# A change to a kernel

A Trainium2 kernel in raw Bass. Each change is traced through the code before it is run; then its result is given, and at the end why.

## The inputs

From the reference program:

~~~python
kernel_name = 'mk_decoder_preln_d2_seqx_r4_43e170'
~~~

The reference program's inputs, by name, type and shape:

~~~text
x: float32 [16, 112, 256]
ctx_1024: float32 [16, 375, 256]
mask_Bx1x1xS2_ik0: int32 [16, 1, 1, 375]
L0_attn_Wq: float32 [256, 1024]
L0_attn_bq: float32 [1024]
L0_attn_Wk: float32 [256, 1024]
L0_attn_bk: float32 [1024]
L0_attn_Wv: float32 [256, 1024]
L0_attn_bv: float32 [1024]
L0_attn_Wo: float32 [1024, 256]
L0_attn_bo: float32 [256]
L0_xattn_W_out: float32 [256, 256]
L0_ffn_n1_w: float32 [256]
L0_ffn_n2_w: float32 [256]
L0_ffn_wq: float32 [256, 256]
L0_ffn_wk: float32 [256, 256]
L0_ffn_wv: float32 [256, 256]
L0_ffn_wo: float32 [256, 256]
L0_ffn_qn_w: float32 [16]
L0_ffn_kn_w: float32 [16]
L0_ffn_gate_w: float32 [4, 256]
L0_ffn_e0_up: float32 [512, 256]
L0_ffn_e0_down: float32 [256, 512]
L0_ffn_e1_w1: float32 [512, 256]
L0_ffn_e1_w2: float32 [512, 256]
L0_ffn_e1_down: float32 [256, 512]
L0_ffn_e2_l1: float32 [512, 256]
L0_ffn_e2_l2: float32 [512, 512]
L0_ffn_e2_l3: float32 [512, 512]
L0_ffn_e2_l4: float32 [256, 512]
L0_ffn_e3_down: float32 [256, 256]
L0_ffn_e3_up: float32 [512, 256]
L0_ffn_e3_out: float32 [256, 512]
L1_attn_W_dq: float32 [256, 64]
L1_attn_W_uq: float32 [64, 256]
L1_attn_W_dkv: float32 [256, 64]
L1_attn_W_uk: float32 [64, 256]
L1_attn_W_uv: float32 [64, 256]
L1_attn_W_o: float32 [256, 256]
L1_xattn_q_w: float32 [256, 256]
L1_xattn_q_b: float32 [256]
L1_xattn_k_w: float32 [256, 256]
L1_xattn_k_b: float32 [256]
L1_xattn_v_w: float32 [256, 256]
L1_xattn_v_b: float32 [256]
L1_xattn_o_w: float32 [256, 256]
L1_xattn_o_b: float32 [256]
L1_ffn_packed_weight: int32 [16384]
L1_ffn_weight_scale: float32 [1]
L1_ffn_bias: float32 [256]
~~~

## The kernel

This version passes the check below. Parts that the changes do not touch are left out, as marked.

~~~python
from contextlib import ExitStack
import numpy as np
import concourse.bass as bass
from concourse import mybir
F32 = mybir.dt.float32
BF16 = mybir.dt.bfloat16
I32 = mybir.dt.int32
F32R = mybir.dt.float32r
ALU = mybir.AluOpType
ACT = mybir.ActivationFunctionType
AX_X = mybir.AxisListType.X
P = 128
B, S, D = 16, 112, 256
# ... lines 14 to 19 left out
KT = D // P
HID = 512
FT = HID // P
FREE = 64
DO = D - FREE
# ... lines 25 to 97 left out
        self.sem, self.base = sem, base
    def at(self, value):
        return value + self.base if not isinstance(value, int) else max(value, 0) and value + self.base
# ... lines 101 to 114 left out
def bank_pairs():
# ... lines 116 to 120 left out
    for b in range(B + 1):
        for what, n in [("s", n) for n in range(3)] + [("t", n) for n in range(3)] + [("s", 3)] + [("t", n) for n in range(3, 6)]:
            if what == "s" and on(b):
                x, y = (0, 1) if b == 0 else sorted(range(3), key=lambda i: since[i])[0:2]
                pairs["s", b, n] = [claim(x, ("nb", 8 * b + 2 * n + 1)), claim(y, ("nb", 8 * b + 2 * n + 2))]
            m = b - 1
            if what == "t" and on(m):
                x = min(range(1 if b == B else 0, 3), key=lambda i: since[i])
# ... lines 129 to 134 stand in the diff
        def sb(name, shape, dt=F32):
            return ctx.enter_context(nc.sbuf_tensor(name, shape, dt))
        def sems(prefix, names):
            return {n: Counter(ctx.enter_context(nc.semaphore(f"{prefix}_{n}")), 0) for n in names.split()}
        banks = ctx.enter_context(nc.psum_tensor("banks", [P, 8, 512], F32))
        pb = [banks[:, i, :] for i in range(8)]
# ... lines 141 to 158 left out
        def xb_(b, lo=0, hi=D):
            return X[0:S, bass.ds(b * D + lo, hi - lo)]
        def yb_(b, lo=0, hi=D):
            return Y[:, bass.ds((b + Y_SHIFT) % B * D + lo, hi - lo)]
# ... lines 163 to 169 left out
        wqk1, wv1, wo1 = sb("wqk1", [P, KT, 2 * D]), sb("wv1", [P, KT, D]), sb("wo1", [P, KT, DO])
# ... lines 171 to 173 left out
        up0, dn0 = sb("up0", [P, KT, HID]), sb("dn0", [P, FT, DO])
        g1, u1, dn1 = sb("g1", [P, KT, HID]), sb("u1", [P, KT, HID]), sb("dn1", [P, FT, DO])
        l1, l2, l3, dn2 = sb("l1", [P, KT, HID]), sb("l2", [P, FT, HID]), sb("l3", [P, FT, HID]), sb("dn2", [P, FT, DO])
        d3, up3, dn3 = sb("d3", [P, KT, D]), sb("up3", [P, KT, HID]), sb("dn3", [P, FT, DO])
        wdd = sb("wdd", [P, KT, P])
        wuqk, wuv = sb("wuqk", [P, 2, D]), sb("wuv", [P, D])
        wo4, wq5, wk5, wv5, wo5 = (Y_room[:, i * 512:(i + 1) * 512].rearrange("p (k n) -> p k n", k=KT) for i in range(5))
# ... lines 181 to 199 left out
        A = sems("A", "mv pc xn xb xt xte pg pj ex ph sg sm ds nd chain den rd sc bc nm wd xu")
        Bs = sems("B", "vr xq qs ue ut sg nb mt me mr st ex pv den nm ot oe kt ke cp0 cp1 cp2 cp3 cv0 cv1")
        for n in "mv xn chain wd xu".split():
            Bs[n] = Counter(A[n].sem, B)
        Bs["pc"] = Counter(A["pc"].sem, 2 * B)
        W = sems("W", "mv xn chain y mid pcc pcx xt xte qk qr sq ss rc r qkn rope xb k0 k1 k2 k3 t7 qe "
                      "sg nb sp nt nte mr st ex pv ue ut den nm ot oe v ve wd xu")
# ... lines 207 to 209 left out
        Fs = sems("F", "am sm sh sa cl sf mm st xt xte")
        for n in "mv xn xu".split():
            Fs[n] = Counter(A[n].sem, 2 * B)
        Fs["xb"] = Counter(A["xb"].sem, B)
# ... lines 214 to 216 left out
        def ln_stats(s, b):
            nc.vector.wait_ge(s["xn"].sem, s["xn"].at(b))
            nc.vector.bn_stats(stats[:, :], xb_(b)).then_inc(s["chain"].sem, 1)
        def ln_rstd(s, b, n_pc):
            nc.gpsimd.wait_ge(s["mv"].sem, s["mv"].at(b + 1))
            nc.gpsimd.tensor_tensor(rstd[:, 0:1], mv[:, 1:2], kcol[:, 1, 0:1], ALU.add).then_inc(s["pc"].sem, 1)
            nc.gpsimd.wait_ge(s["pc"].sem, s["pc"].at(b * n_pc + 1))
            nc.gpsimd.tensor_tensor(rstd[:, 1:2], rstd[:, 0:1], kcol[:, 0, 0:1], ALU.pow).then_inc(s["pc"].sem, 1)
        def ln_apply(s, b, dst, n_pc, src_free):
# ... lines 226 to 228 left out
            return nc.vector.tensor_scalar(dst, xb_(b), mv[:, 0:1], rstd[:, 1:2], ALU.subtract, ALU.mult)
# ... lines 230 to 234 left out
        def products(dst, lhs, rhs):
            for k, (a, w) in enumerate(zip(lhs, rhs)):
                last = nc.tensor.matmul(dst, a, w, start=(k == 0), stop=(k == len(lhs) - 1))
            return last
# ... lines 239 to 294 left out
        c_oT = take(P, KT * S, "p (k s) -> p k s", k=KT)
# ... lines 296 to 298 left out
        c_cT = [take(P, S) for _ in range(4)]
# ... lines 300 to 318 left out
        m_rest = [Y_room[0:S, (B - 2) * D + i * DO:(B - 2) * D + (i + 1) * DO] for i in range(2)]
# ... lines 320 to 324 left out
        F_PARTS = [(0, 8), (8, 14), (14, 16)]
# ... lines 326 to 328 left out
        def bcast(eng, dst, name, sem, parts=S):
            eng.dma_start(dst, T[name].partition_broadcast(parts)).then_inc(sem.sem, 16)
        @block.sync
        def _(sp):
# ... lines 333 to 414 left out
            for t in range(TILES):
                sp.dma_start(X[S:P, (t + 1) * D + FREE:(t + 2) * D], wuv[0:PIECE, 0:DO]).then_inc(ld["e0"].sem, 16)
# ... lines 417 to 444 left out
            def rests(i):
                sp.wait_ge(M["acc"].sem, M["acc"].at(ACCS * ((WHOLE // 2 * (i + 1) + 1) // PER)))
                for j in range(WHOLE // 2):
                    t = WHOLE // 2 * i + j
                    sp.dma_start(m_rest[i][PIECE * j:PIECE * (j + 1), :], X[S:P, (t + 1) * D + FREE:(t + 2) * D]).then_inc(ld[("e0", "e3")[i]].sem, 16)
# ... lines 450 to 460 left out
            for b in range(B - LATE):
                sp.wait_ge(Fs["xu"].sem, Fs["xu"].at(b + 1))
                sp.dma_start(out[b], xb_(b)).then_inc(Fs["st"].sem, 16)
            sp.wait_ge(Fs["st"].sem, Fs["st"].at(16 * B))
        @block.tensor
        def _(pe):
# ... lines 467 to 487 left out
            def output_a(b, lo=0, hi=8):
                if lo == 0:
                    pe.wait_ge(A["nm"].sem, A["nm"].at(2 * b + 2))
                    pe.wait_ge(A["xu"].sem, A["xu"].at(b))
# ... lines 492 to 498 left out
                if hi == 8:
                    last.then_inc(A["wd"].sem, 1)
            def phase_a(p):
# ... lines 502 to 529 left out
                def normed(p):
                    pe.wait_ge(A["xn"].sem, A["xn"].at(2 * p + 2))
                    pe.wait_ge(A["xu"].sem, A["xu"].at(2 * p - 2))
# ... lines 533 to 548 left out
                if p == 2:
                    pe.wait_ge(A["xu"].sem, A["xu"].at(2 * p - 1))
# ... lines 551 to 571 left out
            def queries_b(b):
                pe.wait_ge(Bs["xn"].sem, Bs["xn"].at(b + 2))
                pe.wait_ge(Bs["oe"].sem, Bs["oe"].at(b - 2))
                if b < 2:
                    pe.wait_ge(A["xu"].sem, A["xu"].at((B - 2, B - 1, B)[b + 1]))
# ... lines 577 to 589 left out
            def output_b(b):
                pe.wait_ge(Bs["oe"].sem, Bs["oe"].at(b + 1))
# ... lines 592 to 594 left out
                products(pb[7][0:S, 0:D], [b_oT[:, k * S:(k + 1) * S] for k in range(KT)],
                         [wx0[:, k, :] for k in range(KT)]).then_inc(Bs["wd"].sem, 1)
            def sums_t(b):
                pe.wait_ge(Bs["ue"].sem, Bs["ue"].at(b + 1))
                pe.wait_ge(Bs["qs"].sem, Bs["qs"].at(min(b + 4, B)))
                pe.wait_ge(Bs["xu"].sem, Bs["xu"].at(b))
# ... lines 601 to 706 left out
            def project_qk(n):
                pe.wait_ge(W["qr"].sem, W["qr"].at(n))
                pe.wait_ge(W["xte"].sem, W["xte"].at(n + 1))
                xT = c_xnT[n % 4]
                if n < B:
                    last = products(pb[0][0:S, :], [xT[:, k, :] for k in range(KT)], [wqk1[:, k, :] for k in range(KT)])
                elif n < 2 * B:
                    last = products(pb[0][:, 0:S], [wdd[:, k, :] for k in range(KT)], [xT[:, k, :] for k in range(KT)])
                else:
                    w = n % 4
                    pe.wait_ge(W[f"k{w}"].sem, W[f"k{w}"].at(16 * ((n - 2 * B) // 4 + 1)))
                    products(pb[0][0:S, 0:D], [xT[:, k, :] for k in range(KT)], [wq5[:, k, :] for k in range(KT)])
                    last = products(pb[0][0:S, D:2 * D], [e_ctx[w][:, k, :] for k in range(KT)],
                                    [wk5[:, k, :] for k in range(KT)])
                last.then_inc(W["qk"].sem, 1)
            def project_v(n):
                if n < B:
                    lhs, rhs = c_xnT[n % 4], wv1
                elif n >= 2 * B:
                    lhs, rhs = e_ctx[n % 4], wv5
                if B <= n < 2 * B:
                    last = products(pb[1][0:S, 0:D], [c_cT[n % 4]], [wuv[:, :]])
                else:
                    last = products(pb[1][0:S, 0:D], [lhs[:, k, :] for k in range(KT)], [rhs[:, k, :] for k in range(KT)])
                last.then_inc(W["v"].sem, 1)
            def to_columns(n):
                if B <= n < 2 * B:
                    pe.wait_ge(W["qr"].sem, W["qr"].at(n + 1))
                    for m in range(4):
                        last = T3.matmul(pb[7][:, m * S:(m + 1) * S], wuqk[:, m // 2, (m % 2) * P:(m % 2 + 1) * P],
                                         c_cT[n % 4], start=True, stop=True)
# ... lines 738 to 753 left out
            def product_f(q):
                pe.wait_ge(Fs["xte"].sem, Fs["xte"].at(q + 1))
                pe.wait_ge(Fs["xu"].sem, Fs["xu"].at(2 * (q - 3)))
                if q == 0:
                    pe.wait_ge(pre["tern"].sem, 4)
                    pe.wait_ge(W["xu"].sem, W["xu"].at(3 * B - 2))
                if q == 1:
                    pe.wait_ge(W["ue"].sem, W["ue"].at(3 * B))
                for i in range(2):
                    last = products(bank_f(q)[0:S, i * D:(i + 1) * D],
                                    [f_xT[q % 4][:, i, k, :] for k in range(KT)], [tern[:, k, :] for k in range(KT)])
                last.then_inc(Fs["mm"].sem, 1)
            def columns_m(i):
# ... lines 767 to 770 left out
                elif i == 2:
                    pe.wait_ge(W["xu"].sem, W["xu"].at(B - 2))
# ... lines 773 to 778 left out
            def opening(m):
# ... lines 780 to 785 left out
                if m == 3:
                    pe.wait_ge(W["xu"].sem, W["xu"].at(B - 1))
                products(pb[UP_BANK[m]][:, 0:GN], [up0[:, k, m * P:(m + 1) * P] for k in range(KT)],
                         [m_xfT[:, k, 0:GN] for k in range(KT)]).then_inc(M["up"].sem, 1)
            def masked(bank, kind):
                o = SLOT * bank
                for j in range(4):
                    n = min(SLOT, S - SLOT * j)
# ... lines 794 to 799 stand in the diff
                for g in range(first, last_step):
                    if 3 * B <= g < 3 * B + 2:
                        turned_f(g - 3 * B)
                    if lo == 0 and g == B:
                        columns_m(0)
                        columns_m(1)
                    if lo == 0 and g == B + 1:
                        opening(0)
                        opening(1)
                    if live(g):
# ... lines 810 to 822 left out
                    if live(g - 2):
# ... lines 824 to 827 left out
                        pe.wait_ge(W["nte"].sem, W["nte"].at(min(g, hi)))
# ... lines 829 to 835 left out
                    if live(g + 1):
                        pe.wait_ge(W["oe"].sem, W["oe"].at(g - 2))
                        pe.wait_ge(W["qe"].sem, W["qe"].at(g + 1))
                        to_columns(g + 1)
                    if live(g):
# ... lines 841 to 856 stand in the diff
                        pe.wait_ge(W["qe"].sem, W["qe"].at(min(g + 2, hi)))
                        pe.wait_ge(W["oe"].sem, W["oe"].at(n))
                        for t in range(4):
                            last = T3.transpose(pb[7][0:S, t * P:(t + 1) * P], c_u[:, t * S:(t + 1) * S], ident)
                        last.then_inc(W["ut"].sem, 1)
                    if lo == 0 and g == B:
                        columns_m(2)
                    if lo == 0 and g == B + 1:
# ... lines 865 to 867 left out
                    if live(g - 1):
                        n = g - 1
                        pe.wait_ge(W["mr"].sem, W["mr"].at(64 * (n + 1)))
                        for j in range(4):
                            if j % 2 == 0:
                                pe.wait_ge(W["nb"].sem, W["nb"].at(2 * min(g + 1, hi) - 1 + j // 2))
# ... lines 874 to 880 left out
                                last = T3.matmul(pb[2 + j][0:S, 2 * k * S:2 * (k + 1) * S], c_kT[n % 3][o:o + SLOT, k, :],
                                                 c_qd[n % 3][o:o + SLOT, k, :, :].rearrange("p e s -> p (e s)"),
                                                 start=False, stop=(k == 1))
                        last.then_inc(W["st"].sem, 1)
                    if live(g):
# ... lines 886 to 892 stand in the diff
                    if live(g - 2):
                        n = g - 2
                        pe.wait_ge(W["nm"].sem, W["nm"].at(n + 1))
                        transposes(c_o, S, KT, pb[7]).then_inc(W["ot"].sem, 1)
                    if lo == 0 and g == B + 1:
                        opening(3)
                    if live(g + 4):
                        pe.wait_ge(W["xn"].sem, W["xn"].at(g + 5))
                        pe.wait_ge(W["xte"].sem, W["xte"].at(g + 4))
                        if live(g):
# ... lines 903 to 906 left out
            def second_to_third():
# ... lines 908 to 927 left out
                project_qk(2)
# ... lines 929 to 942 left out
                pe.wait_ge(Bs["xu"].sem, Bs["xu"].at(B))
# ... lines 944 to 966 left out
            def beside(n):
                if n < B:
                    columns_m(n)
                elif n == 17:
                    logits_of_columns()
                elif n == 18:
                    logits()
            def phase_m(i, first, last):
                use = [FT if first else 0]
                def up(w, m, src, kn, ready):
# ... lines 977 to 982 left out
                    products(pb[UP_BANK[n % 4]][:, 0:GN], [w[:, k, m * P:(m + 1) * P] for k in range(kn)],
# ... lines 984 to 988 left out
                def down(w, hsrc, e, ready):
                    for sem, v in ready:
                        pe.wait_ge(sem.sem, sem.at(v))
                    for j in range(PER):
# ... lines 993 to 995 left out
                        elif n == 2:
                            pe.wait_ge(G["le"].sem, G["le"].at(1))
                        products(pb[4 + n % 4][:, 0:DO], [hsrc[:, k, j * P:(j + 1) * P] for k in range(FT)],
# ... lines 999 to 1035 left out
            project_qk(B + 2)
# ... lines 1037 to 1053 left out
        def _(pool):
# ... lines 1055 to 1063 left out
            def spread_values(b, u, half):
# ... lines 1065 to 1070 left out
                g_.tensor_tensor(b_bias[u], b_mt[:, bass.ds(b * NKC, NKC)],
                                 cst[0:KC, C_LT:C_LT + 1].to_broadcast([KC, NKC]), ALU.add)
                g_.tensor_tensor(b_cv[u][:, :, :, 0:HD], heads, zero, ALU.add).then_inc(Bs["vr"].sem, 1)
            def phase_a(b):
                if b < B:
                    ln_rstd(A, b, 2)
                if b > 1:
                    pool.wait_ge(A["xn"].sem, A["xn"].at(b - 1))
                    pool.wait_ge(ld["bo"].sem, 16)
                    g_.tensor_tensor(xb_(b - 2), xb_(b - 2), bo0, ALU.add).then_inc(A["xb"].sem, 1)
# ... lines 1081 to 1092 left out
            def rstd_of(n):
                pool.wait_ge(W["mv"].sem, W["mv"].at(n + 1))
                pc, c = (W["pcc"], 3 * n) if n < B else (W["pcx"], 2 * (n - B))
                g_.tensor_tensor(rstd[:, 0:1], mv[:, 1:2], kcol[:, 1, 0:1], ALU.add).then_inc(pc.sem, 1)
                pool.wait_ge(pc.sem, pc.at(c + 1))
                g_.tensor_tensor(rstd[:, 1:2], rstd[:, 0:1], kcol[:, 0, 0:1], ALU.pow).then_inc(pc.sem, 1)
            def early(g):
# ... lines 1100 to 1103 left out
                if on(g + 2):
# ... lines 1105 to 1107 left out
                    g_.tensor_tensor(c_r[n % 2], c_ss, kcol[:, 2, :], ALU.add).then_inc(W["rc"].sem, 1)
# ... lines 1109 to 1112 left out
            def phase_b(b, u, half):
# ... lines 1114 to 1119 left out
                if isinstance(b, int) and b == 0:
                    pool.wait_ge(A["xu"].sem, A["xu"].at(B))
# ... lines 1122 to 1131 left out
            for i, (lo, hi) in enumerate(((0, SOON), (SOON, B))):
                pool.wait_ge(G["sq"].sem, G["sq"].at(hi))
                sums, factors = rms[:, lo:hi], rms[:, B + lo:B + hi]
                g_.tensor_tensor(sums, sums, kcol[:, 4, lo:hi], ALU.mult).then_inc(G["pc"].sem, 1)
                pool.wait_ge(G["pc"].sem, G["pc"].at(3 * i + 1))
                g_.tensor_tensor(sums, sums, kcol[:, 2, lo:hi], ALU.add).then_inc(G["pc"].sem, 1)
                pool.wait_ge(G["pc"].sem, G["pc"].at(3 * i + 2))
                g_.tensor_tensor(factors, sums, kcol[:, 0, lo:hi], ALU.pow).then_inc(G["pc"].sem, 1)
            def phase_g(b, u, half):
                g_.tensor_tensor(xb_(b), xb_(b), yb_(b), ALU.add).then_inc(G["xy"].sem, 1)
            pool.wait_ge(W["xu"].sem, W["xu"].at(B))
# ... lines 1143 to 1150 left out
            for g in range(B - 1, 3 * B + 6):
                if on(g - 4 - 2 * B):
                    n = g - 4 - 2 * B
                    pool.wait_ge(Fs["mv"].sem, Fs["mv"].at(n + 1))
                    g_.tensor_tensor(rstd_f[:, 0:1], mv_f[:, 1:2], kcol[:, 1, 0:1], ALU.add).then_inc(Fs["pc"].sem, 1)
                    pool.wait_ge(Fs["pc"].sem, Fs["pc"].at(2 * n + 1))
                    g_.tensor_tensor(rstd_f[:, 1:2], rstd_f[:, 0:1], kcol[:, 0, 0:1], ALU.pow).then_inc(Fs["pc"].sem, 1)
                if on(g - 5 - 2 * B):
# ... lines 1159 to 1161 left out
                    g_.tensor_tensor(xb_(n), xb_(n), b6[:, :], ALU.add).then_inc(Fs["xb"].sem, 1)
                if on(g + 3 - 2 * B):
# ... lines 1164 to 1166 left out
                    g_.tensor_tensor(xb_(n % B), xb_(n % B), b5[:, 3, :], ALU.add).then_inc(W["xb"].sem, 1)
                if on(g + 2 - 2 * B):
# ... lines 1169 to 1171 left out
                    g_.tensor_tensor(c_qk, c_sq, c_t2, ALU.add).then_inc(W["qkn"].sem, 1)
# ... lines 1173 to 1175 left out
        def _(act):
            a_ = nc.scalar
            def phase_a(p):
                for g in range(8):
                    act.wait_ge(A["pj"].sem, A["pj"].at(12 * p + g + 1))
                    act.wait_ge(A["ph"].sem, A["ph"].at(8 * p + g - 1))
                    a_.activation(a_e[:, g % 2, :], a_z[:, g % 2, :], ACT.Exp, bias=minus_one[:, :]).then_inc(A["ex"].sem, 1)
                if p == 2:
                    act.wait_ge(Bs["kt"].sem, 1)
                    a_.activation(b_mt.rearrange("p (b c) -> p c b", c=NKC),
                                  pb[7][0:KC, 0:NKC * B].rearrange("p (c b) -> p c b", c=NKC), ACT.Copy).then_inc(Bs["ke"].sem, 1)
                if p + 1 < B // 2:
                    normed(p + 1)
            def normed(p):
                act.wait_ge(A["xt"].sem, A["xt"].at(p + 1))
                act.wait_ge(A["pg"].sem, A["pg"].at(12 * (p - 1)))
                a_.activation(a_xnT[p % 2].rearrange("p k (i s) -> p i k s", i=2),
                              pb[7][:, 0:4 * S].rearrange("p (i k s) -> p i k s", i=2, k=KT), ACT.Copy).then_inc(A["xte"].sem, 1)
            act.wait_ge(pre["m1"].sem, 3)
            a_.activation(a_e[:, 0, 0:1], minus_one[:, :], ACT.Exp, bias=minus_one[:, :])
# ... lines 1196 to 1198 left out
            def phase_b(b, w, quarter):
                if on(b - 2):
                    act.wait_ge(Bs["pv"].sem, Bs["pv"].at(2 * (b - 1)))
                    act.wait_ge(Bs["ut"].sem, Bs["ut"].at(b - 2))
                    a_.activation(b_u, pb[6][:, 0:4 * S], ACT.Copy).then_inc(Bs["ue"].sem, 1)
                if on(b + 1):
                    act.wait_ge(Bs["xq"].sem, Bs["xq"].at(b + 2))
                    act.wait_ge(Bs["st"].sem, Bs["st"].at(6 * (b - 2)))
                    for g in range(2):
                        last = a_.activation(b_q[(w + 1) % 4][:, :, g, :], pb[7][:, 0:QN].rearrange("p (k s) -> p k s", k=QUAD), ACT.Copy,
# ... lines 1209 to 1213 left out
                if on(b - 2):
                    act.wait_ge(Bs["ot"].sem, Bs["ot"].at(b - 1))
                    act.wait_ge(Bs["mt"].sem, Bs["mt"].at(min(b + 1, B)))
                    act.wait_ge(Bs["wd"].sem, Bs["wd"].at(b - 2))
                    a_.activation(b_oT, pb[7][:, 0:KT * S], ACT.Copy).then_inc(Bs["oe"].sem, 1)
                if on(b - 0):
# ... lines 1220 to 1222 left out
                    a_.activation(b_nt, pb[7][0:2 * H, 2 * P:2 * P + S], ACT.Copy).then_inc(Bs["me"].sem, 1)
            def weights(b, n, v):
# ... lines 1225 to 1230 left out
                a_.activation(b_pT[g][:, c, :, :], banks[0:KC, 2 * x:2 * x + 2, 0:QN], ACT.Exp,
                              bias=b_bias[v][:, c:c + 1]).then_inc(Bs["ex"].sem, 1)
            act.wait_ge(Bs["ke"].sem, 1)
            def columns_f(q):
                act.wait_ge(Fs["xt"].sem, Fs["xt"].at(q + 1))
                act.wait_ge(Fs["mm"].sem, Fs["mm"].at(q - 3))
                a_.activation(f_xT[q % 4].rearrange("p i k s -> p (i k s)"), pb[4 if q > 2 and q % 2 else 1][:, 0:4 * S], ACT.Identity,
                              bias=minus_round[:, :]).then_inc(Fs["xte"].sem, 1)
            def rounded_f(q):
                act.wait_ge(Fs["sm"].sem, Fs["sm"].at(9 if q == B // 2 - 1 else 6))
                act.wait_ge(Fs["xt"].sem, Fs["xt"].at(q - 3))
                for i in range(2):
                    n = 2 * q + i
                    a_.activation(f_q[q % 4][:, i * D:(i + 1) * D], f_xn[:, n * D:(n + 1) * D], ACT.Identity,
                                  bias=plus_round[0:S, :], scale=f_s[:, B + n:B + n + 1]).then_inc(Fs["sa"].sem, 1)
            def columns_m(i):
                act.wait_ge(G["xt"].sem, G["xt"].at(i + 1))
                for k in range(KT):
# ... lines 1249 to 1256 left out
                    last = a_.activation(dst, src, ACT.Copy, scale=n12[:, 2 + k:3 + k])
                last.then_inc(G["xte"].sem, 1)
            def gelu_of(m):
                act.wait_ge(M["up"].sem, M["up"].at(m + 1))
                a_.activation(m_h0[:, m, :], pb[UP_BANK[m]][:, 0:GN], ACT.Gelu).then_inc(M["ev"].sem, 1)
            def squares_c(n):
                act.wait_ge(W["qk"].sem, W["qk"].at(n + 1))
                act.wait_ge(W["ss"].sem, W["ss"].at(n))
                a_.activation(c_sq, pb[0][0:S, :], ACT.Square, scale=HD ** -0.5).then_inc(W["sq"].sem, 1)
                act.wait_ge(W["qkn"].sem, W["qkn"].at(n - 1))
                a_.activation(c_raw[n % 2], pb[0][0:S, :], ACT.Copy).then_inc(W["qr"].sem, 1)
            def columns_c(n):
                act.wait_ge(W["xt"].sem, W["xt"].at(n + 1))
                act.wait_ge(W["v"].sem, W["v"].at(n - 3))
                if n < B:
                    for k in range(KT):
                        last = a_.activation(c_xnT[n % 4][:, k, :], pb[1][:, k * S:(k + 1) * S], ACT.Copy,
                                             scale=n12[:, k:k + 1])
# ... lines 1275 to 1280 stand in the diff
                for e in range(2):
                    f = qn2[:, e:e + 1] if n < B else cst[:, C_PAR + e:C_PAR + e + 1]
                    a_.activation(c_qd[n % 3][:, :, e, :], pb[7][:, 0:KT * S].rearrange("p (k s) -> p k s", k=KT),
                                  ACT.Copy, scale=f)
                f = qkn[:, 1:2] if n < B else 1.0
                a_.activation(c_kT[n % 3].rearrange("p k s -> p (k s)"), pb[7][:, KT * S:2 * KT * S], ACT.Copy,
                              scale=f).then_inc(W["qe"].sem, 1)
            def attention(lo, hi, first, last_step):
                def live(n):
                    return lo <= n < hi
                for g in range(first, last_step):
                    if 3 * B <= g < 3 * B + 2:
# ... lines 1293 to 1303 stand in the diff
                        gelu_of(g - B - 1)
                    if live(g - 2):
                        n = g - 2
                        act.wait_ge(W["pv"].sem, W["pv"].at(n + 1))
                        act.wait_ge(W["ut"].sem, W["ut"].at(n))
# ... lines 1309 to 1314 stand in the diff
                        act.wait_ge(G["sq"].sem, G["sq"].at(n))
                        a_.activation(c_junk, yb_(n), ACT.Square, accum_out=rms[:, n:n + 1]).then_inc(G["sq"].sem, 1)
                    if lo == 0 and g == B:
                        for i in range(3):
                            columns_m(i)
                    if lo == 0 and g == B + 1:
                        gelu_of(0)
                    if live(g - 1):
# ... lines 1323 to 1325 left out
                        for i in range(2):
                            a_.activation(c_pT[:, i * 8 * S:(i + 1) * 8 * S].rearrange("p (j n) -> p j n", j=2),
                                          banks[0:S, 2 + 2 * i:4 + 2 * i, 0:4 * S], ACT.Exp).then_inc(W["ex"].sem, 1)
                    if live(g):
                        act.wait_ge(W["nt"].sem, W["nt"].at(g + 1))
                        act.wait_ge(W["mr"].sem, W["mr"].at(64 * g))
                        a_.activation(c_nT, pb[6][0:3 * H, 0:S], ACT.Copy).then_inc(W["nte"].sem, 1)
                    if live(g - 2):
                        n = g - 2
                        act.wait_ge(W["ot"].sem, W["ot"].at(n + 1))
                        act.wait_ge(W["wd"].sem, W["wd"].at(n))
                        a_.activation(c_oT.rearrange("p k s -> p (k s)"), pb[7][:, 0:KT * S], ACT.Copy).then_inc(W["oe"].sem, 1)
            def sums_b(b):
                act.wait_ge(Bs["pv"].sem, Bs["pv"].at(2 * (b + 1)))
                act.wait_ge(Bs["ut"].sem, Bs["ut"].at(b))
                a_.activation(b_u, pb[6][:, 0:4 * S], ACT.Copy).then_inc(Bs["ue"].sem, 1)
            def results_b(b):
                act.wait_ge(Bs["ot"].sem, Bs["ot"].at(b + 1))
                act.wait_ge(Bs["wd"].sem, Bs["wd"].at(b))
                a_.activation(b_oT, pb[7][:, 0:KT * S], ACT.Copy).then_inc(Bs["oe"].sem, 1)
# ... lines 1346 to 1367 left out
            def beside(n):
                if FT - 1 <= n < B:
                    columns_m(n)
                elif n == 17:
                    act.wait_ge(G["lt"].sem, G["lt"].at(1))
                    a_.activation(g_lt[:, 0:2 * P], pb[6][:, 0:2 * P], ACT.Copy)
                    a_.activation(g_lt[0:96, 2 * P:4 * P], pb[6][0:96, 2 * P:4 * P], ACT.Copy).then_inc(G["ls"].sem, 1)
                elif n == 18:
                    act.wait_ge(G["lg"].sem, G["lg"].at(1))
                    rows = pb[6].rearrange("p (j i e) -> p i j e", j=QUAD, i=4)
                    a_.activation(g_lg[:, 0:48].rearrange("p (i j e) -> p i j e", i=3, j=QUAD), rows[:, 0:3, :, 0:4], ACT.Copy)
                    a_.activation(g_lg[:, 48:56].rearrange("p (j e) -> p j e", j=2), rows[:, 3, 0:2, 0:4], ACT.Copy).then_inc(G["le"].sem, 1)
                elif n == 19:
                    act.wait_ge(G["wt"].sem, G["wt"].at(1))
                    a_.activation(g_b2, g_a, ACT.Exp).then_inc(G["wt"].sem, 1)
            def phase_m(i, first):
# ... lines 1384 to 1387 left out
                for n, (what, dst, m) in enumerate(plan):
# ... lines 1389 to 1392 left out
                    if what == "gelu":
                        a_.activation(dst[:, m, :], src, ACT.Gelu).then_inc(M["ev"].sem, 1)
                    elif what == "gate":
                        act.wait_ge(M["h1"].sem, M["h1"].at(4 * i + m - 1))
                        a_.activation(m_s[:, m % 2, :], src, ACT.Tanh, scale=0.5)
                        a_.activation(m_g[:, m % 2, :], src, ACT.Copy).then_inc(M["ev"].sem, 1)
                    else:
                        a_.activation(m_u[:, m % 2, :], src, ACT.Copy).then_inc(M["ev"].sem, 1)
# ... lines 1401 to 1405 left out
            a_.activation(table_call[:, :], minus_one[:, :], ACT.Exp, bias=minus_one[:, :])
# ... lines 1407 to 1411 left out
            for b in range(B - LATE, B):
                act.wait_ge(Fs["xu"].sem, Fs["xu"].at(b + 1))
                act.dma_start(out[b], xb_(b)).then_inc(Fs["st"].sem, 16)
        @block.vector
        def _(dve):
# ... lines 1417 to 1431 left out
            def denominators(b):
                dve.wait_ge(A["ds"].sem, A["ds"].at(b + 1))
                v_.tensor_scalar(a_den, pb[6][:, 0:S], 1e-6, None, ALU.add).then_inc(A["den"].sem, 1)
                dve.wait_ge(A["den"].sem, A["den"].at(b + 1))
                v_.reciprocal(a_rd, a_den).then_inc(A["rd"].sem, 1)
            def normalised(b):
                dve.wait_ge(A["bc"].sem, 32 * (b + 1))
                dve.wait_ge(A["nd"].sem, A["nd"].at(b + 1))
                dve.wait_ge(A["wd"].sem, A["wd"].at(b))
# ... lines 1441 to 1443 left out
            def residual_a(b):
                dve.wait_ge(A["wd"].sem, A["wd"].at(b + 1))
                dve.wait_ge(A["xb"].sem, A["xb"].at(b + 1))
                v_.tensor_tensor(xb_(b), xb_(b), pb[6 if b == B - 1 else 7][0:S, 0:D], ALU.add).then_inc(A["xu"].sem, 1)
            def phase_a(p):
# ... lines 1449 to 1456 left out
                def z_of(g):
# ... lines 1458 to 1461 left out
                    v_.tensor_tensor(a_z[:, g % 2, :].rearrange("p (m s) -> p m s", m=2),
                                     pb[g % 2][:, 0:4 * S].rearrange("p (m s) -> p m s", m=2), bias,
                                     ALU.add).then_inc(A["pj"].sem, 1)
# ... lines 1465 to 1470 left out
                def v_of(i, g):
                    dve.wait_ge(A["pg"].sem, A["pg"].at(12 * p + 9 + 2 * i + g))
                    dve.wait_ge(A["nd"].sem, A["nd"].at(2 * p + i))
                    v_.tensor_tensor(a_v[:, 8 * g:8 * g + 8, :],
                                     pb[g][0:S, :].rearrange("s (h e) -> s h e", h=8),
                                     bv0[:, g * 512:(g + 1) * 512].rearrange("s (h e) -> s h e", h=8),
                                     ALU.add).then_inc(A["pj"].sem, 1)
# ... lines 1478 to 1534 left out
            def queries(b):
# ... lines 1536 to 1539 left out
                for a in range(2):
                    dst = b_xs.rearrange("s (k c a e) -> s a k c e", k=QUAD, a=2, c=2)[:, a, :, :, 0:HD]
                    src = xb_(b + 1).rearrange("s (k a c e) -> s a k c e", k=QUAD, a=2, c=2)[:, a]
                    last = v_.tensor_scalar(dst, src, mv[:, 0:1], rstd[:, 1:2], ALU.subtract, ALU.mult)
                last.then_inc(Bs["xn"].sem, 1)
            def phase_b(b, u, half):
# ... lines 1546 to 1557 left out
                if on(b - 3):
                    dve.wait_ge(Bs["wd"].sem, Bs["wd"].at(b - 2))
                    v_.tensor_tensor(xb_(b - 3), xb_(b - 3), pb[7][0:S, 0:D], ALU.add).then_inc(Bs["xu"].sem, 1)
# ... lines 1561 to 1584 left out
            v_.tensor_scalar(bqk0[:, :], bqk0[:, :], 1.0, None, ALU.add).then_inc(pre["bias1"].sem, 1)
# ... lines 1586 to 1601 left out
            def rotary(n):
                dve.wait_ge(W["qr"].sem, W["qr"].at(n + 1))
# ... lines 1604 to 1607 left out
                for lo, hi in ((0, 8), (8, 0)):
                    sin = cst[0:S, C_SIN + lo:C_SIN + lo + 8].unsqueeze(1).to_broadcast([S, 32, 8])
                    last = v_.tensor_tensor(t3[:, :, lo:lo + 8], z3[:, :, hi:hi + 8], sin, ALU.mult)
# ... lines 1611 to 1627 left out
            def rows_m(b):
                dve.wait_ge(G["pc"].sem, G["pc"].at(3 if b < SOON else 6))
                dve.wait_ge(G["xt"].sem, G["xt"].at(b - 1))
                v_.tensor_scalar(g_xf[b % 2], yb_(b), rms[:, B + b:B + b + 1], None, ALU.mult).then_inc(G["xf"].sem, 1)
            def variance_c(n):
# ... lines 1633 to 1636 left out
                v_.tensor_scalar(rstd[:, 4:5], rstd[:, 3:4], RMS_EPS, None, ALU.add).then_inc(W["mid"].sem, 1)
            def normed_c(n):
                dve.wait_ge(W["r"].sem, W["r"].at(n + 1))
                dve.wait_ge(W["qr"].sem, W["qr"].at(n + 1))
# ... lines 1641 to 1645 left out
            def sums_c(n):
                dve.wait_ge(W["sq"].sem, W["sq"].at(n + 1))
                dve.wait_ge(W["rc"].sem, W["rc"].at(n))
                v_.tensor_reduce(c_ss, c_sq.rearrange("s (h e) -> s h e", e=HD), AX_X, ALU.add).then_inc(W["ss"].sem, 1)
            def row_c(n):
                if n < B:
                    dve.wait_ge(W["pcc"].sem, W["pcc"].at(3 * n + 2))
                    v_.tensor_scalar(yb_(n), xb_(n), mv[:, 0:1], rstd[:, 1:2], ALU.subtract,
# ... lines 1654 to 1657 left out
                    v_.tensor_scalar(c_h, yb_(n), rstd[:, 5:6], None, ALU.mult).then_inc(W["xn"].sem, 1)
                else:
                    dve.wait_ge(W["pcx"].sem, W["pcx"].at(2 * (n - B) + 2))
                    dve.wait_ge(W["xt"].sem, W["xt"].at(n))
                    v_.tensor_scalar(c_h, xb_(n % B), mv[:, 0:1], rstd[:, 1:2], ALU.subtract,
                                     ALU.mult).then_inc(W["xn"].sem, 1)
            def stats_c(n):
                dve.wait_ge(W["xn"].sem, W["xn"].at(n))
                if n >= 2 * B:
                    dve.wait_ge(W["xu"].sem, W["xu"].at(n - B + 1))
                if n - B in SPLIT:
                    i = SPLIT.index(n - B)
                    dve.wait_ge(ld[("e0", "e3")[i]].sem, 16 * ((2 + TILES, 3)[i] + WHOLE // 2))
                    v_.tensor_tensor(xb_(n - B, FREE), xb_(n - B, FREE), m_rest[i], ALU.add).then_inc(pre["kn"].sem, 1)
                    dve.wait_ge(pre["kn"].sem, i + 2)
                v_.bn_stats(stats[:, :], xb_(n % B)).then_inc(W["chain"].sem, 1)
# ... lines 1674 to 1679 stand in the diff
                for g in range(first, last_step):
                    if lo == 0 and g == B:
                        for i in range(FT):
                            rows_m(i)
                    if live(g + 4) and g + 4 < B:
                        variance_c(g + 4)
                    if live(g + 1) and g + 1 < B:
                        normed_c(g + 1)
                    if live(g + 2) and g + 2 < B:
                        sums_c(g + 2)
                    if live(g + 2) and g + 2 >= 2 * B:
                        n = g + 2
                        dve.wait_ge(W["qk"].sem, W["qk"].at(n + 1))
                        dve.wait_ge(W["rope"].sem, W["rope"].at(n - 2 * B))
                        v_.tensor_tensor(c_z, pb[0][0:S, :], b5[:, 0:2, :].rearrange("s i n -> s (i n)"),
                                         ALU.add).then_inc(W["qr"].sem, 1)
                    if live(g):
# ... lines 1697 to 1703 left out
                        dve.wait_ge(W["pv"].sem, W["pv"].at(g - 1))
                        src = pb[1][0:S, 0:D].rearrange("s (h e) -> s h e", h=H)
                        if g < 2 * B:
                            v_.tensor_copy(c_v[g % 2][:, :, 0:HD], src).then_inc(W["ve"].sem, 1)
# ... lines 1708 to 1722 stand in the diff
                        dve.wait_ge(W["ot"].sem, W["ot"].at(n))
                        normalise(W, n, pb[7][0:S, :].rearrange("s (h e) -> s h e", e=32), c_rc, c_o)
                    if live(g + 2) and g + 2 >= 2 * B:
                        rotary(g + 2)
                    if live(g + 4):
# ... lines 1728 to 1733 stand in the diff
                variance_c(n)
                row_c(n)
                stats_c(n + 1)
            def second_to_third():
# ... lines 1738 to 1769 left out
            def weights():
# ... lines 1771 to 1776 left out
                step(v_.tensor_reduce(g_red, p3, AX_X, ALU.add))
# ... lines 1778 to 1786 left out
                step(v_.tensor_tensor(g_cmp, g_cmp, g_cmp2, ALU.add))
                step(v_.tensor_reduce(g_b2, g_cmp.rearrange("s (n f) -> s n f", f=4), AX_X, ALU.add))
                step(v_.tensor_scalar(g_b2, g_b2, 2.0, None, ALU.is_lt))
                step(v_.tensor_tensor(g_w, g_b2, g_a, ALU.mult))
                step(v_.tensor_reduce(g_red, w3, AX_X, ALU.add))
                step(v_.tensor_scalar(g_red, g_red, 1e-8, None, ALU.add))
# ... lines 1793 to 1795 left out
            def phase_m(i, first, last):
                for m in range(FT):
# ... lines 1798 to 1801 left out
                    v_.scalar_tensor_tensor(m_t[:, m % 2, :], m_s[:, m % 2, :], 1.0, m_g[:, m % 2, :], ALU.add,
# ... lines 1803 to 1808 left out
                for e in range(4):
                    for j in range(PER):
# ... lines 1811 to 1815 left out
                        rows = X[:, bass.ds((t + 1) * D + FREE, DO)]
                        v_.scalar_tensor_tensor(rows, pb[4 + n % 4][:, 0:DO], g_w[:, bass.ds(t * 4 + e, 1)], rows,
                                                ALU.mult, ALU.add).then_inc(M["acc"].sem, 1)
# ... lines 1819 to 1826 left out
            for q in range(4):
# ... lines 1828 to 1831 left out
                v_.tensor_scalar(tern[:, :, 64 * q:64 * q + 64], enc[:, :, :], -1.0, None, ALU.add).then_inc(pre["tern"].sem, 1)
# ... lines 1833 to 1837 left out
            def f_row(b):
                dve.wait_ge(Fs["pc"].sem, Fs["pc"].at(2 * (b + 1)))
                v_.tensor_scalar(f_xn[:, b * D:(b + 1) * D], xb_(b), mv_f[:, 0:1], rstd_f[:, 1:2],
# ... lines 1841 to 1845 left out
            def scale_f(h):
                lo, hi = F_PARTS[h]
                dve.wait_ge(Fs["am"].sem, Fs["am"].at(hi))
                v_.tensor_scalar(f_am[:, lo:hi], f_am[:, lo:hi], 1e-5, None, ALU.max).then_inc(Fs["sm"].sem, 1)
                dve.wait_ge(Fs["sm"].sem, Fs["sm"].at(3 * h + 1))
                v_.reciprocal(f_s[:, lo:hi], f_am[:, lo:hi]).then_inc(Fs["sm"].sem, 1)
                v_.tensor_scalar(f_sc[:, lo:hi], f_am[:, lo:hi], wscale[:, 0:1], 1.0 / 127, ALU.mult, ALU.mult)
                dve.wait_ge(Fs["sm"].sem, Fs["sm"].at(3 * h + 2))
                v_.tensor_scalar(f_s[:, B + lo:B + hi], f_s[:, lo:hi], 127.0, None, ALU.mult).then_inc(Fs["sm"].sem, 1)
            def shifted_f(q):
                dve.wait_ge(Fs["sm"].sem, Fs["sm"].at(3))
                for i in range(2):
                    n = 2 * q + i
                    v_.tensor_scalar(f_q[q][:, i * D:(i + 1) * D], f_xn[:, n * D:(n + 1) * D], f_s[:, B + n:B + n + 1],
                                     ROUND, ALU.mult, ALU.add).then_inc(Fs["sh"].sem, 1)
# ... lines 1861 to 1864 left out
            def residual_f(q):
                dve.wait_ge(Fs["mm"].sem, Fs["mm"].at(q + 1))
                for i in range(2):
                    n = 2 * q + i
                    dve.wait_ge(Fs["xb"].sem, Fs["xb"].at(n + 1))
                    v_.scalar_tensor_tensor(xb_(n), pb[(2, 3, 5, 6)[q % 4] if q else 0][0:S, i * D:(i + 1) * D], f_sc[:, n:n + 1], xb_(n),
                                            ALU.mult, ALU.add).then_inc(Fs["xu"].sem, 1)
            def f_step(b):
                if on(b - 1):
                    f_row(b - 1)
                if on(b):
                    dve.wait_ge(W["xu"].sem, W["xu"].at(2 * B + b + 1))
                    v_.bn_stats(stats_f[:, :], xb_(b)).then_inc(Fs["sf"].sem, 1)
# ... lines 1878 to 1902 left out
def kernel(**inputs):
# ... lines 1904 to 1914 left out
    arrays = {
# ... lines 1916 to 1922 left out
        "wq": a(f + "wq").T, "wk": a(f + "wk").T, "wv": a(f + "wv").T, "wo": a(f + "wo").T[:, FREE:],
        "gate": a(f + "gate_w").T,
        "e0_up": a(f + "e0_up").T, "e0_down": a(f + "e0_down").T[:, FREE:],
        "w1": a(f + "e1_w1").T, "w2": a(f + "e1_w2").T, "e1_down": a(f + "e1_down").T[:, FREE:],
        "l1": a(f + "e2_l1").T, "l2": a(f + "e2_l2").T, "l3": a(f + "e2_l3").T, "l4": a(f + "e2_l4").T[:, FREE:],
# ... lines 1928 to 1944 left out
~~~

## The check

Each version is built for the chip and then run in the instruction-level simulator with its race detector on. The run must end, and the outputs must be finite and agree with the reference within bounds. A version can fail by a data race, a semaphore race, a deadlock, NaN or inf, wrong values, a read of memory that it has not written, or a refusal by the build. The simulator fills memory that was never written with NaN and refuses most reads of bytes that still belong to an earlier tile.

## Change 1, to the kernel above

~~~diff
--- before.py
+++ after.py
@@ -129,6 +129,8 @@
                 pairs["t", m, n] = claim(x, ("ex", 6 * m + n + 1))
                 last0 = 6 * m + n + 1 if x == 0 else last0
     return pairs, last0
+def projected_first(g):
+    return B <= g < 2 * B - 3
 def decoder_kernel(nc, T, out):
     ctx = ExitStack()
     with ctx:
@@ -794,6 +796,15 @@
                     rows = pb[2 + bank][SLOT * j:SLOT * j + n, 0:4 * S].rearrange("p (h s) -> p h s", h=4)
                     T3.matmul(rows, small_ident[o:o + SLOT, 0:n], mask_block[o:o + SLOT, kind, j, :].unsqueeze(1).to_broadcast([SLOT, 4, S]),
                               start=True, stop=False, tile_position=(o, SLOT * j))
+            def output_c(n, projected):
+                pe.wait_ge(W["oe"].sem, W["oe"].at(n + 1))
+                pe.wait_ge(W["xu"].sem, W["xu"].at(n))
+                pe.wait_ge(W["qr"].sem, W["qr"].at(projected))
+                if n == 3 * B - 2:
+                    pe.wait_ge(Fs["xu"].sem, Fs["xu"].at(2))
+                w, width = (wo1, DO) if n < B else (wo4, D) if n < 2 * B else (wo5, D)
+                products(pb[7 if n == B - 1 else 0][0:S, 0:width], [c_oT[:, m, :] for m in range(KT)],
+                         [w[:, m, :] for m in range(KT)]).then_inc(W["wd"].sem, 1)
             def attention(lo, hi, first, last_step):
                 def live(n):
                     return lo <= n < hi
@@ -841,16 +852,11 @@
                         pe.wait_ge(W["ve"].sem, W["ve"].at(g))
                         pe.wait_ge(W["xte"].sem, W["xte"].at(min(g + 4, hi)))
                         project_v(g)
-                    if live(g - 3):
-                        n = g - 3
-                        pe.wait_ge(W["oe"].sem, W["oe"].at(n + 1))
-                        pe.wait_ge(W["xu"].sem, W["xu"].at(n))
-                        pe.wait_ge(W["qr"].sem, W["qr"].at(min(g + 3, hi)))
-                        if n == 3 * B - 2:
-                            pe.wait_ge(Fs["xu"].sem, Fs["xu"].at(2))
-                        w, width = (wo1, DO) if n < B else (wo4, D) if n < 2 * B else (wo5, D)
-                        products(pb[7 if n == B - 1 else 0][0:S, 0:width], [c_oT[:, m, :] for m in range(KT)],
-                                 [w[:, m, :] for m in range(KT)]).then_inc(W["wd"].sem, 1)
+                    if projected_first(g):
+                        pe.wait_ge(W["xu"].sem, W["xu"].at(max(g - 3, B)))
+                        project_qk(g + 3)
+                    elif live(g - 3):
+                        output_c(g - 3, min(g + 3, hi))
                     if live(g - 2):
                         n = g - 2
                         pe.wait_ge(W["ue"].sem, W["ue"].at(n + 1))
@@ -886,7 +892,10 @@
                         pe.wait_ge(W["sp"].sem, W["sp"].at(4 * (g + 1)))
                         pe.wait_ge(W["ue"].sem, W["ue"].at(g - 1))
                         T3.transpose(pb[6][0:3 * H, 0:S], c_n3, ident[0:S, 0:S]).then_inc(W["nt"].sem, 1)
-                    if live(g + 3):
+                    if projected_first(g):
+                        if live(g - 3):
+                            output_c(g - 3, g + 4)
+                    elif live(g + 3):
                         if live(g - 3):
                             pe.wait_ge(W["xu"].sem, W["xu"].at(g - 2))
                         project_qk(g + 3)
@@ -1275,6 +1284,10 @@
                 else:
                     last = a_.activation(c_xnT[n % 4].rearrange("p k s -> p (k s)"), pb[1][:, 0:KT * S], ACT.Copy)
                 last.then_inc(W["xte"].sem, 1)
+            def compressed(n):
+                act.wait_ge(W["qk"].sem, W["qk"].at(n + 1))
+                act.wait_ge(W["v"].sem, W["v"].at(n - 3))
+                a_.activation(c_cT[n % 4], pb[0][:, 0:S], ACT.Copy).then_inc(W["qr"].sem, 1)
             def halves_c(n):
                 act.wait_ge(W["t7"].sem, W["t7"].at(n + 1))
                 act.wait_ge(W["st"].sem, W["st"].at(n - 2))
@@ -1293,11 +1306,8 @@
                         columns_f(g - 3 * B)
                     if live(g + 2) and g + 2 < B:
                         squares_c(g + 2)
-                    if live(g + 2) and B <= g + 2 < 2 * B:
-                        n = g + 2
-                        act.wait_ge(W["qk"].sem, W["qk"].at(n + 1))
-                        act.wait_ge(W["v"].sem, W["v"].at(n - 3))
-                        a_.activation(c_cT[n % 4], pb[0][:, 0:S], ACT.Copy).then_inc(W["qr"].sem, 1)
+                    if live(g + 2) and B <= g + 2 < B + 3:
+                        compressed(g + 2)
                     if live(g + 3):
                         columns_c(g + 3)
                     if lo == 0 and g > B + 1:
@@ -1309,6 +1319,8 @@
                         a_.activation(c_u, pb[6][:, 0:4 * S], ACT.Copy).then_inc(W["ue"].sem, 1)
                     if live(g + 1):
                         halves_c(g + 1)
+                    if projected_first(g):
+                        compressed(g + 3)
                     if live(g - 4) and g - 4 < B:
                         n = g - 4
                         act.wait_ge(W["xu"].sem, W["xu"].at(n + 1))
@@ -1674,6 +1686,14 @@
                 dve.wait_ge(W["chain"].sem, W["chain"].at(n + 1))
                 v_.memset(rstd[:, 7:8], 0.0)
                 v_.bn_aggr(mv[:, :], stats[:, :]).then_inc(W["mv"].sem, 1)
+            def residual_c(n):
+                dve.wait_ge(W["wd"].sem, W["wd"].at(n + 1))
+                if n < B:
+                    v_.tensor_tensor(yb_(n, FREE), yb_(n, FREE), pb[7 if n == B - 1 else 0][0:S, 0:DO], ALU.add).then_inc(W["xu"].sem, 1)
+                else:
+                    if n >= 2 * B:
+                        dve.wait_ge(W["xb"].sem, W["xb"].at(n - 2 * B + 1))
+                    v_.tensor_tensor(xb_(n % B), xb_(n % B), pb[0][0:S, 0:D], ALU.add).then_inc(W["xu"].sem, 1)
             def attention(lo, hi, first, last_step, follow):
                 def live(n):
                     return lo <= n < hi
@@ -1708,15 +1728,8 @@
                         else:
                             v_.tensor_tensor(c_v[g % 2][:, :, 0:HD], src, b5[:, 2, :].rearrange("s (h e) -> s h e", h=H),
                                              ALU.add).then_inc(W["ve"].sem, 1)
-                    if live(g - 3):
-                        n = g - 3
-                        dve.wait_ge(W["wd"].sem, W["wd"].at(n + 1))
-                        if n < B:
-                            v_.tensor_tensor(yb_(n, FREE), yb_(n, FREE), pb[7 if n == B - 1 else 0][0:S, 0:DO], ALU.add).then_inc(W["xu"].sem, 1)
-                        else:
-                            if n >= 2 * B:
-                                dve.wait_ge(W["xb"].sem, W["xb"].at(n - 2 * B + 1))
-                            v_.tensor_tensor(xb_(n % B), xb_(n % B), pb[0][0:S, 0:D], ALU.add).then_inc(W["xu"].sem, 1)
+                    if live(g - 3) and not projected_first(g):
+                        residual_c(g - 3)
                     if live(g - 2):
                         n = g - 2
                         dve.wait_ge(W["ut"].sem, W["ut"].at(n + 1))
@@ -1728,6 +1741,8 @@
                         row_c(g + 4)
                     if live(g + 5):
                         stats_c(g + 5)
+                    if live(g - 3) and projected_first(g):
+                        residual_c(g - 3)
                     if follow is not None:
                         follow(g - 3 - 2 * B)
             def first_rows(n):
~~~

### Trace

1. The hunks, in order.
- `projected_first(g)` is new: `B <= g < 2 * B - 3`. With B = 16 it is true for g = 16..28. It has no argument for the call's `lo` or `hi`.
- PE gains `output_c(n, projected)`, with the old waits on `oe`, `xu`, `qr` and `Fs["xu"]`, the product into bank 0 or 7, and the `wd` increment.
- PE's mid-step block becomes: if `projected_first(g)`, wait `W["xu"]` at `max(g - 3, B)` and issue `project_qk(g + 3)`; otherwise the old output.
- PE's late-step block becomes: if `projected_first(g)`, issue the output if `live(g - 3)`; otherwise the old projection.
- ACT gains `compressed(n)`: it waits `qk` and `v`, copies bank 0 to `c_cT[n % 4]` and increments `qr`.
- ACT calls `compressed(g + 2)` only for g + 2 in 16..18, if live, and `compressed(g + 3)` whenever `projected_first(g)`, after `halves_c`.
- DVE gains `residual_c(n)`: it waits `wd`, adds bank 0 or 7 into Y or X, and increments `xu`. It is called in the old place, or at the end of the step if `projected_first(g)`.

2. Which calls of `attention` reach g = 16..28? Items 0..15 update Y through `wo1`, items 16..31 use `wdd`, `wuqk` and `wo4`, and items 32..47 use `wq5` and `wo5`. The call lines themselves are left out. The body has `if lo == 0 and g == B`, `if lo == 0 and g == B + 1`, and ACT's `if lo == 0 and g > B + 1:` followed by `gelu_of(g - B - 1)`. So the call with lo = 0 does reach g = 16 and 17, and at least 18 on ACT: `gelu_of(1)` belongs to g = 18.

3. What is hi in that call? After it comes `phase_m`, then PE's `project_qk(B + 2)`, which opens item 18 by hand just as `second_to_third` opens item 2 with `project_qk(2)`. In the lo = 0 call, `opening(3)` at g = 17 waits `W["xu"]` at 15, and `columns_m(2)` at g = 16 waits it at 14. These are the drain steps of items 13 and 14. Were hi above 16, g = 16 would run `live(g)` for a layer whose input is still to get the expert sums of `phase_m`. So lo = 0 goes with hi = 16, and the steps from g = 16 on only drain it.

4. The early steps of that call, as a baseline. At g = 0 `projected_first` is false, `live(-3)` is false, and the late block runs `project_qk(3)`, as before. At g = 10, `output_c(7, min(13, 16))` gives the old waits: `oe` 8, `xu` 7, `qr` 13. DVE runs `residual_c(7)` in the old place. At g = 15, `output_c(12, 16)` waits `xu` 12 and raises `wd` to 13; DVE then raises `xu` to 13. Nothing has changed through g = 15.

5. Now g = 16, lo = 0, hi = 16, on PE. The old code took `live(13)`: it issued output 13 with waits `oe` 14, `xu` 13 and `qr` 16. The new code tests `projected_first(16)` first, which is true. It runs:
`pe.wait_ge(W["xu"].sem, W["xu"].at(max(g - 3, B)))`, that is `max(13, 16)` = 16, and then `project_qk(19)`.
`output_c(13, 20)` comes only in the later block of the same step, behind this wait.

6. Can `W["xu"]` reach 16 by then? `W` is made by `sems`, so its base is 0, and the name is not among those aliased for `Fs` or `Bs`. The printed increments of `W["xu"]` are in `residual_c`, one per item. Item n waits `W["wd"]` at n + 1, which comes from `output_c(n)`. After g = 15, items 0..12 have been issued, so `wd` is at most 13 and `xu` at most 13. DVE's `residual_c(13)` needs `wd` 14, whose increment sits behind PE's wait for `xu` 16. PE waits on DVE and DVE on PE. Does another engine raise it? The printed Pool and ACT lines only wait on `W["xu"]`: Pool at 16 before its next phase, ACT at n + 1 for the squares of Y. The cycle is not broken.

7. A second fault lies at the same place. `output_c(13, g + 4)` would wait `W["qr"]` at 20 inside a call whose own items bring `qr` only to 16. ACT at g = 16 calls `compressed(19)` with no live test, waiting `qk` at 20 in its own queue. PE would have to project item 19 before items 16..18, whose opening comes after this call. Even without step 6, the numbering is out of step in this call.

8. Is the intended call, from lo = 16, sound on its own? At g = 16 the wait is `xu` 16, met once the first layer has finished; `project_qk(19)` waits `qr` 19, from `compressed(18)` earlier in ACT's step 16. ACT's `compressed(19)` then gives `qr` 20. At g = 19, PE waits `xu` 16, projects item 22 into bank 0, then `output_c(16, 23)` waits `qr` 23, so the copy out of bank 0 precedes the overwrite. `residual_c(16)` at the end of DVE's step raises `xu` to 17, and g = 20 waits `max(17, 16)` = 17 before writing bank 0 again.

9. The end of the window. At g = 28, `project_qk(31)` waits `xu` 25 and `output_c(25, 32)` waits `qr` 32, given by `compressed(31)`. At g = 29 the old order returns: `output_c(26, 32)` waits `xu` 26 and `qr` 32, and then `project_qk(32)` waits `xu` 27. DVE's `residual_c(26)` is back in the middle of its step. The bank 0 handovers printed here are closed by `qr` and `xu`.

10. The changed operands are moved lines: ACT and DVE read bank 0, PE writes PSUM, and no new tile is allotted. Legality and space raise nothing.

11. Ranking. The steady window of the second call looks sound, but the predicate goes by g alone and also fires in the drain of the lo = 0 call. There PE blocks at g = 16 for `xu` 16 with 13 reachable, on every schedule, before anything of the new window runs. The printed order of items 0..15 is otherwise unchanged up to that point, so no race or wrong value is expected first. The run should stop with PE, DVE and the engines behind them waiting for ever.

Verdict before the run: it deadlocks (chance of passing: 4 in 100).

### Result

The version deadlocked.

~~~text
DeadlockException: Deadlock detected!
simulate(): machine quiescent with 17 timeline(s) still parked — deadlock:
  core 0 I-11788: parked on SemWait { wait: SyncWait { sync_type: semaphore, id: 229, ant_name: Some("G_sq"), wait_mode: sem_ge_imm, wait_value: Some(16), wait_reg: None }, receive_overhead_ns: 35 }
  core 0 I-13373: parked on SemWait { wait: SyncWait { sync_type: semaphore, id: 195, ant_name: Some("W_qk"), wait_mode: sem_ge_imm, wait_value: Some(20), wait_reg: None }, receive_overhead_ns: 4 }
  core 0 I-16633: parked on SemWait { wait: SyncWait { sync_type: semaphore, id: 220, ant_name: Some("W_ut"), wait_mode: sem_ge_imm, wait_value: Some(15), wait_reg: None }, receive_overhead_ns: 11 }
[cut]
~~~

## Trying a fix

Steps 5 to 7 found this: in the lo = 0 drain, ACT's `compressed(19)` waits `W_qk` 20. DVE's `W_ut` 15 is item 14 at g = 16; `G_sq` 16 matches Pool's last count. PE's line is cut. Each use of `projected_first(g)` needs `live(g)`.

~~~diff
--- before.py
+++ after.py
@@ -853,5 +853,5 @@
                         pe.wait_ge(W["xte"].sem, W["xte"].at(min(g + 4, hi)))
                         project_v(g)
-                    if projected_first(g):
+                    if live(g) and projected_first(g):
                         pe.wait_ge(W["xu"].sem, W["xu"].at(max(g - 3, B)))
                         project_qk(g + 3)
@@ -893,5 +893,5 @@
                         pe.wait_ge(W["ue"].sem, W["ue"].at(g - 1))
                         T3.transpose(pb[6][0:3 * H, 0:S], c_n3, ident[0:S, 0:S]).then_inc(W["nt"].sem, 1)
-                    if projected_first(g):
+                    if live(g) and projected_first(g):
                         if live(g - 3):
                             output_c(g - 3, g + 4)
@@ -1320,5 +1320,5 @@
                     if live(g + 1):
                         halves_c(g + 1)
-                    if projected_first(g):
+                    if live(g) and projected_first(g):
                         compressed(g + 3)
                     if live(g - 4) and g - 4 < B:
@@ -1729,5 +1729,5 @@
                             v_.tensor_tensor(c_v[g % 2][:, :, 0:HD], src, b5[:, 2, :].rearrange("s (h e) -> s h e", h=H),
                                              ALU.add).then_inc(W["ve"].sem, 1)
-                    if live(g - 3) and not projected_first(g):
+                    if live(g - 3) and not (live(g) and projected_first(g)):
                         residual_c(g - 3)
                     if live(g - 2):
@@ -1742,5 +1742,5 @@
                     if live(g + 5):
                         stats_c(g + 5)
-                    if live(g - 3) and projected_first(g):
+                    if live(g) and live(g - 3) and projected_first(g):
                         residual_c(g - 3)
                     if follow is not None:
~~~

With hi = 16, `live(g)` is false from g = 16, so outputs 13 to 15 and their residuals return to the old drain order. With lo = 16 and hi at least 32 it stays true for g = 16..28, keeping the new order. The hidden risk is that second window: `compressed(19)` needs `xte` 20 and PE's earlier projection, and left-out waits may close a cycle. The printed `qr` and `xu` counts meet, so passing is likely. Chance of passing: 87 in 100.

The patched version passed the check.

The pass confirms that the deadlock is gone and that none hidden behind it shows in the simulator; the patched version was not run on a chip. The patch cures the fault and gives up nothing of the steady window. "needs `live(g)`" is too strong: any test that is false in the drain and true for g = 16..28 of the second call would do. The forecast's `lo` and `hi` were inferred from left-out call lines. No hunk was tested alone.

## Why change 1 failed

The deciding rule comes from the code: no wait can be met by an increment that stands behind it in a cycle of waits. Before the change, `live(g - 3)` let the drain issue its outputs behind waits that earlier steps meet, and `live(g + 3)` kept it from projecting items of the next range. A chip would hang too: the Trainium skill, in "Debugging Trainium Hangs", names unsatisfiable semaphore waits as a cause of hangs.

The trace in hindsight. The verdict before the run was right. Steps 5 and 6 decided it; that PE stopped at `xu` 16 is read from the code, since its line is cut from the message, while the `W_qk` 20 and `W_ut` 15 lines fit it. Step 6 has one false reason, "the name is not among those aliased": `xu` stands in both alias lists, but those take `A[n].sem`, so `W["xu"]` is still a separate semaphore and the conclusion holds. The step also left out that DVE stops earlier, on `W["ut"]` 15, before `residual_c(13)`. Steps 2 and 3 inferred the bounds from left-out call lines; the message and the pass agree with them. Step 7's second fault is real, and the `W_qk` 20 line shows its ACT side; the patched version lacks it. The pass supports steps 8 and 9 in the simulator.

To carry over. When a reordering is chosen by a step index in a function called for several ranges, run the drain steps of the earlier range too, and compare each new wait with the increments issued before it.
